# A change to a kernel

A Trainium2 kernel in Tile. Each change is traced through the code before it is run; then its result is given, and at the end why.

## The inputs

From the reference program:

~~~python
kernel_name = 'mk_sandwich_d1_jaxref_r4_2e9ffb'
_drawn_inputs = setup_inputs
def setup_inputs(seed: int=0):
    np.random.seed(seed)
    _w = jnp.asarray
    def _L0_attn_setup():
        import math
        import jax, jax.numpy as jnp
        import numpy as np
        N_HEADS = 16
        D_EMBED = 256
        key = jax.random.key(seed)
        ks = jax.random.split(key, 5)
        b, l, d = (2, 512, D_EMBED)
        return {'x': jax.random.normal(ks[0], (b, l, d), dtype=jnp.float32), 'w_in': jax.random.normal(ks[1], (3 * d, d), dtype=jnp.float32) * 0.02, 'b_in': jax.random.normal(ks[2], (3 * d,), dtype=jnp.float32) * 0.02, 'w_out': jax.random.normal(ks[3], (d, d), dtype=jnp.float32) * 0.02, 'b_out': jax.random.normal(ks[4], (d,), dtype=jnp.float32) * 0.02}
    _L0_attn_in = _L0_attn_setup()
    def _L0_ffn_setup():
        import jax, jax.numpy as jnp
        import numpy as np
        B, S, D, F, E, R = (4, 512, 256, 1024, 8, 4)
        key = jax.random.key(seed)
        ks = jax.random.split(key, 8)
        s_in = 1.0 / np.sqrt(D)
        s_ff = 1.0 / np.sqrt(F)
        return {'hidden_states': jax.random.normal(ks[0], (B, S, D), jnp.float32), 'gate_W': jax.random.normal(ks[1], (E, D), jnp.float32) * s_in, 'gate_b': jnp.zeros((E,), jnp.float32), 'wi_W': jax.random.normal(ks[2], (F, D), jnp.float32) * s_in, 'wi_b': jnp.zeros((F,), jnp.float32), 'wo_W': jax.random.normal(ks[3], (D, F), jnp.float32) * s_ff, 'wo_b': jnp.zeros((D,), jnp.float32), 'lora_A': jax.random.normal(ks[4], (E, R, D), jnp.float32) * s_in, 'lora_B': jax.random.normal(ks[5], (E, F, R), jnp.float32) * 0.02}
    _L0_ffn_in = _L0_ffn_setup()
    _d = {'L0_attn_x': _L0_attn_in['x'], 'L0_attn_w_in': _L0_attn_in['w_in'], 'L0_attn_b_in': _L0_attn_in['b_in'], 'L0_attn_w_out': _L0_attn_in['w_out'], 'L0_attn_b_out': _L0_attn_in['b_out'], 'L0_ffn_gate_W': _L0_ffn_in['gate_W'], 'L0_ffn_gate_b': _L0_ffn_in['gate_b'], 'L0_ffn_wi_W': _L0_ffn_in['wi_W'], 'L0_ffn_wi_b': _L0_ffn_in['wi_b'], 'L0_ffn_wo_W': _L0_ffn_in['wo_W'], 'L0_ffn_wo_b': _L0_ffn_in['wo_b'], 'L0_ffn_lora_A': _L0_ffn_in['lora_A'], 'L0_ffn_lora_B': _L0_ffn_in['lora_B']}
    _x0 = _d['L0_attn_x']
    _d['L0_attn_x'] = jax.random.normal(jax.random.fold_in(jax.random.key(seed), 1), (8, 512, 256), dtype=_x0.dtype)
    del _x0
    return _d
def setup_inputs(seed=0):
    import zlib
    import numpy as np
    out = dict(_drawn_inputs(seed))
    spreads = {'L0_ffn_gate_b': (0.0, 0.1), 'L0_ffn_wi_b': (0.0, 0.1), 'L0_ffn_wo_b': (0.0, 0.1)}
    factors = {}
    for name, (base, spread) in spreads.items():
        noise = np.random.default_rng([zlib.crc32(name.encode()), seed]).standard_normal(out[name].shape)
        drawn = base * np.exp(spread * noise) if base else spread * noise
        out[name] = jnp.asarray(drawn.astype(out[name].dtype))
    for name, factor in factors.items():
        out[name] = (out[name] * factor).astype(out[name].dtype)
    return out
~~~

## The kernel

This version passes the check below.

~~~python
from contextlib import ExitStack
import numpy as np
import concourse.bass as bass
import concourse.tile as tile
from concourse import mybir
from concourse._compat import with_exitstack
from concourse.masks import make_identity
F32 = mybir.dt.float32
F32R = mybir.dt.float32r
AF = mybir.ActivationFunctionType
ALU = mybir.AluOpType
AX = mybir.AxisListType
P = 128
H = 16
HD = 16
NE = 8
R = 4
EPS = 1e-5
SCALE = 0.25
@with_exitstack
def kernel_body(
    ctx: ExitStack,
    tc: tile.TileContext,
    x: bass.AP,
    wqk: bass.AP,
    bqk: bass.AP,
    wv: bass.AP,
    bv: bass.AP,
    wout: bass.AP,
    bout: bass.AP,
    wga: bass.AP,
    gb: bass.AP,
    wi: bass.AP,
    lb: bass.AP,
    low: bass.AP,
    wo: bass.AP,
    wob: bass.AP,
    out: bass.AP,
):
    nc = tc.nc
    B, L, D = x.shape
    NC = L // P
    ND = D // P
    F = wi.shape[2]
    NF = F // P
    NG = 2
    NP = 4
    GA = NE + NE * R
    KL = lb.shape[0]
    ER = NE * R
    const = ctx.enter_context(tc.tile_pool(name="const", bufs=1))
    io = ctx.enter_context(tc.tile_pool(name="io", bufs=3))
    work = ctx.enter_context(tc.tile_pool(name="work", bufs=2))
    unit = ctx.enter_context(tc.tile_pool(name="unit", bufs=2))
    small = ctx.enter_context(tc.tile_pool(name="small", bufs=2))
    ps_s = ctx.enter_context(tc.tile_pool(name="ps_s", bufs=3, space=bass.MemoryType.PSUM))
    ps_w = ctx.enter_context(tc.tile_pool(name="ps_w", bufs=2, space=bass.MemoryType.PSUM))
    def f32(t):
        return t.bitcast(F32)
    xts = {}
    def load_x(b):
        xts[b] = io.tile([P, NC, D], F32, tag="xt", name=f"xt_{b}")
        nc.sync.dma_start(out=xts[b], in_=x[b].rearrange("(p c) d -> p c d", c=NC))
    def split(hi, lo, src, eng):
        if eng is nc.gpsimd:
            eng.tensor_scalar(hi, src, 1.0, 0.0, ALU.mult, ALU.add)
        else:
            eng.tensor_copy(hi, src)
        eng.tensor_tensor(lo, src, f32(hi), ALU.subtract)
    def flat(t):
        n = len(t.shape) - 1
        if n == 1:
            return t
        names = "abcdef"[:n]
        return t.rearrange(f"p {' '.join(names)} -> p ({' '.join(names)})")
    def weight(name, src, eng, scale=None):
        hi = const.tile(list(src.shape), F32R, tag=f"{name}h", name=f"{name}h")
        lo = const.tile(list(src.shape), F32R, tag=f"{name}l", name=f"{name}l")
        fs, fh, fl = flat(src), flat(hi), flat(lo)
        n = fs.shape[1]
        for i in range(0, n, 1024):
            m = min(1024, n - i)
            t = work.tile([P, 1024], F32, tag="xn", name=f"{name}_{i}")
            nc.sync.dma_start(out=t[:, :m], in_=fs[:, i : i + m])
            split(fh[:, i : i + m], fl[:, i : i + m], t[:, :m], eng)
        return hi, lo
    def on_all_partitions(name, src):
        t = const.tile([P, src.shape[0]], F32, tag=name, name=name)
        nc.sync.dma_start(out=t, in_=src.partition_broadcast(P))
        return t
    load_x(0)
    wqk_h = const.tile([P, ND, 2, NG, P], F32R, tag="wqkh", name="wqkh")
    wqk_l = const.tile([P, ND, 2, NG, P], F32R, tag="wqkl", name="wqkl")
    wqk_f = work.tile([P, ND, 2, NG, P], F32, tag="xn", name="wqk_f")
    for dc in range(ND):
        nc.sync.dma_start(out=wqk_f[:, dc], in_=wqk[:, dc])
    bqk_sb = const.tile([P, 2, NG], F32, tag="bqk", name="bqk")
    nc.sync.dma_start(out=bqk_sb, in_=bqk)
    for dc in range(ND):
        q_f, k_f = flat(wqk_f[:, dc, 0]), flat(wqk_f[:, dc, 1])
        nc.vector.tensor_scalar(q_f, q_f, SCALE, None, ALU.mult)
        split(flat(wqk_h[:, dc]), flat(wqk_l[:, dc]), flat(wqk_f[:, dc]), nc.vector)
    nc.vector.tensor_scalar(bqk_sb[:, 0], bqk_sb[:, 0], SCALE, None, ALU.mult)
    ident = const.tile([P, P], F32, tag="ident", name="ident")
    make_identity(nc, ident)
    mhalf = const.tile([P, NC], F32, tag="mhalf", name="mhalf")
    nc.gpsimd.memset(mhalf, -0.5)
    rank = const.tile([P, NE], F32, tag="rank", name="rank")
    for e in range(NE):
        nc.gpsimd.memset(rank[:, e : e + 1], float(NE - e))
    wv_h, wv_l = weight("wv", wv, nc.gpsimd)
    bv_sb = on_all_partitions("bv", bv)
    load_x(1)
    late = {}
    def late_weights():
        late["wout"] = weight("wout", wout, nc.gpsimd)
        late["bout"] = on_all_partitions("bout", bout)
        yield
        t = work.tile([P, ND, GA], F32, tag="xn", name="wga_f")
        nc.sync.dma_start(out=t, in_=wga)
        wga_hl = const.tile([P, ND, 2, GA], F32R, tag="wga", name="wga")
        nc.vector.tensor_copy(wga_hl[:, :, 0], t)
        nc.vector.tensor_tensor(wga_hl[:, :, 1], t, f32(wga_hl[:, :, 0]), ALU.subtract)
        late["wga"] = wga_hl
        late["gb"] = on_all_partitions("gb", gb)
        yield
        t = work.tile([P, F], F32, tag="xn", name="lb_f")
        nc.sync.dma_start(out=t[:KL], in_=lb)
        low_sb = const.tile([P, 1], F32, tag="low", name="low")
        nc.sync.dma_start(out=low_sb[:KL], in_=low)
        lbs = const.tile([P, F], F32R, tag="lbs", name="lbs")
        hi = work.tile([P, F], F32R, tag="xn", name="lb_h")
        nc.vector.tensor_copy(hi[:KL], t[:KL])
        nc.vector.scalar_tensor_tensor(
            lbs[:KL], f32(hi[:KL]), low_sb[:KL], t[:KL], ALU.mult, ALU.add
        )
        late["lbs"] = lbs
        yield
        late["wi"] = weight("wi", wi, nc.gpsimd)
        yield
        late["wo"] = weight("wo", wo, nc.gpsimd)
        late["wob"] = on_all_partitions("wob", wob)
        yield
    axs_sb = []
    for i in range(2):
        t = const.tile([P, 2 * P], F32R, tag=f"axs{i}", name=f"axs{i}")
        nc.vector.memset(f32(t[3 * ER : 4 * ER]), 1.0)
        axs_sb.append(t)
    def split_ps(hi, lo, ps, how, bias=None, relu=False):
        func = AF.Relu if relu else AF.Identity
        kw = {} if bias is None else {"bias": bias}
        if how == "A":
            nc.scalar.activation(hi, ps, func, **kw)
            if relu:
                nc.vector.scalar_tensor_tensor(lo, ps, 0.0, f32(hi), ALU.max, ALU.subtract)
            elif bias is None:
                nc.vector.tensor_tensor(lo, ps, f32(hi), ALU.subtract)
            else:
                nc.vector.scalar_tensor_tensor(lo, ps, bias, f32(hi), ALU.add, ALU.subtract)
        else:
            full = work.tile(list(ps.shape), F32, tag="full", name="full", bufs=3)
            nc.scalar.activation(full, ps, func, **kw)
            nc.gpsimd.tensor_scalar(hi, full, 1.0, 0.0, ALU.mult, ALU.add)
            nc.gpsimd.tensor_tensor(lo, full, f32(hi), ALU.subtract)
    def layernorm(src, n, pool, tag, name):
        st = small.tile([P, NC, nc.vector.BN_STATS_DIM], F32, tag="st", name=f"st_{name}")
        mv = small.tile([P, NC, nc.vector.BN_AGGR_DIM], F32, tag="mv", name=f"mv_{name}")
        for c in range(n):
            nc.vector.bn_stats(st[:, c, :], src[:, c, :])
            nc.vector.bn_aggr(mv[:, c, :], st[:, c, :])
        yield
        nr = small.tile([P, 2, NC], F32, tag="nr", name=f"nr_{name}")
        nc.gpsimd.tensor_scalar(nr[:, 1, :n], mv[:, :n, 1], 1.0, EPS, ALU.mult, ALU.add)
        nc.gpsimd.tensor_tensor(nr[:, 1, :n], nr[:, 1, :n], mhalf[:, :n], ALU.pow)
        nc.gpsimd.tensor_scalar(nr[:, 0, :n], mv[:, :n, 0], -1.0, 0.0, ALU.mult, ALU.add)
        dst = pool.tile([P, n, D], F32, tag=tag, name=f"ln_{name}")
        for c in range(n):
            nc.gpsimd.tensor_scalar(
                dst[:, c, :], src[:, c, :], nr[:, 0, c : c + 1], nr[:, 1, c : c + 1],
                ALU.add, ALU.mult,
            )
        yield
        return dst
    def transposed(src, name):
        ps = ps_w.tile([P, ND, 2 * P], F32, tag="ps", name=f"pst_{name}")
        for dc in range(ND):
            for c in range(2):
                nc.tensor.transpose(
                    ps[:, dc, c * P : (c + 1) * P], src[:, c, dc * P : (dc + 1) * P], ident
                )
        return ps
    def three(ps, wh, wl, xh, xl, start=True, stop=True):
        terms = [
            (w, xx)
            for k in range(len(wh))
            for w, xx in ((wh[k], xh[k]), (wh[k], xl[k]), (wl[k], xh[k]))
        ]
        for i, (w, xx) in enumerate(terms):
            nc.tensor.matmul(
                ps, w, xx, start=start and i == 0, stop=stop and i == len(terms) - 1
            )
    state = [{} for _ in range(B)]
    def project(b):
        st = state[b]
        xn = yield from layernorm(xts[b], NC, work, "xn", f"x_{b}")
        xh = work.tile([P, ND, L], F32R, tag="xnh", name=f"xnh_{b}", bufs=1)
        xl = work.tile([P, ND, L], F32R, tag="xnl", name=f"xnl_{b}", bufs=1)
        for h in range(2):
            ps = transposed(xn[:, 2 * h : 2 * h + 2], f"xn_{b}_{h}")
            toks = slice(h * 2 * P, (h + 1) * 2 * P)
            split_ps(xh[:, :, toks], xl[:, :, toks], ps, HOW["xn"])
            yield
        xhs = [xh[:, dc, :] for dc in range(ND)]
        xls = [xl[:, dc, :] for dc in range(ND)]
        for g in range(NG):
            for t in range(2):
                ps = ps_w.tile([P, L], F32, tag="ps", name=f"psqk_{b}_{g}_{t}")
                three(
                    ps,
                    [wqk_h[:, dc, t, g, :] for dc in range(ND)],
                    [wqk_l[:, dc, t, g, :] for dc in range(ND)],
                    xhs, xls,
                )
                hl = work.tile([P, 2, L], F32R, tag="hl", name=f"hl_{b}_{g}_{t}")
                split_ps(
                    hl[:, 0, :], hl[:, 1, :], ps, HOW["qk"], bias=bqk_sb[:, t, g : g + 1]
                )
                rows = work.tile([P, NP, L], F32R, tag="rows", name=f"rows_{b}_{g}_{t}", bufs=4)
                for i in range(2 * NP):
                    head = f32(hl[HD * i : HD * (i + 1)])
                    for u in range(2):
                        src = (head[:, u : u + 1, :].to_broadcast([HD, 2, L]), head)[t]
                        r0 = 64 * (i % 2) + 32 * u
                        nc.sync.dma_start(
                            out=f32(rows[r0 : r0 + 32, i // 2, :]), in_=src
                        )
                st["qk"[t], g] = rows
                yield
        v = work.tile([P, NC, D], F32, tag="v", name=f"v_{b}")
        for c2 in range(NC // 2):
            ps = ps_w.tile([P, 2, D], F32, tag="ps", name=f"psv_{b}_{c2}")
            for i in range(2):
                cols = slice((2 * c2 + i) * P, (2 * c2 + i + 1) * P)
                three(
                    ps[:, i, :],
                    [a[:, cols] for a in xhs], [a[:, cols] for a in xls],
                    [wv_h[:, dc, :] for dc in range(ND)], [wv_l[:, dc, :] for dc in range(ND)],
                )
                yield
            nc.vector.tensor_tensor(
                v[:, 2 * c2 : 2 * c2 + 2, :], ps,
                bv_sb.unsqueeze(1).to_broadcast([P, 2, D]), ALU.add,
            )
        st["v"] = v
    def scores(b, order):
        st = state[b]
        if "esum" not in st:
            st["esum"] = work.tile([P, NC, H], F32, tag="esum", name=f"esum_{b}")
        esum = st["esum"]
        for g, c in order:
            q, k = st["q", g], st["k", g]
            for j in range(NP):
                sc = ps_s.tile([P, 2, L], F32, tag="sc", name=f"sc_{b}_{g}_{c}_{j}")
                for e in range(2):
                    r0 = 64 * e
                    nc.tensor.matmul(
                        sc[:, e, :],
                        q[r0 : r0 + 64, j, c * P : (c + 1) * P],
                        k[r0 : r0 + 64, j, :],
                        start=True, stop=True,
                    )
                nmax = small.tile([P, 2], F32, tag="nmax", name=f"nmax_{b}_{g}_{c}_{j}", bufs=6)
                nc.vector.tensor_reduce(nmax, sc, AX.X, ALU.max, negate=True)
                for e in range(2):
                    h = 8 * g + 2 * j + e
                    nc.scalar.activation(
                        sc[:, e, :], sc[:, e, :], AF.Exp, bias=nmax[:, e : e + 1],
                        accum_out=esum[:, c, h : h + 1],
                    )
                yield
    def attend_and_feed(b, half):
        st = state[b]
        name = f"{b}_{half}"
        cs = slice(2 * half, 2 * half + 2)
        esum, v = st["esum"][:, cs, :], st["v"][:, cs, :]
        asum = small.tile([P, 2, H], F32, tag="asum", name=f"asum_{name}")
        nc.vector.reciprocal(asum, esum)
        nc.vector.tensor_mul(asum, esum, asum)
        o = unit.tile([P, 2, D], F32, tag="o", name=f"o_{name}")
        nc.gpsimd.tensor_tensor(
            o.rearrange("p c (h d) -> p (c h) d", d=HD),
            v.rearrange("p c (h d) -> p (c h) d", d=HD),
            asum.rearrange("p c h -> p (c h)").unsqueeze(2).to_broadcast([P, 2 * H, HD]),
            ALU.mult,
        )
        yield
        ps = transposed(o, f"o_{name}")
        oh = unit.tile([P, ND, 2 * P], F32R, tag="oh", name=f"oh_{name}")
        ol = unit.tile([P, ND, 2 * P], F32R, tag="ol", name=f"ol_{name}")
        split_ps(flat(oh), flat(ol), flat(ps), HOW["o"])
        yield
        wout_h, wout_l = late["wout"]
        y = unit.tile([P, 2, D], F32, tag="y", name=f"y_{name}")
        ps = ps_w.tile([P, 2, D], F32, tag="ps", name=f"psy_{name}")
        for i in range(2):
            cols = slice(i * P, (i + 1) * P)
            three(
                ps[:, i, :],
                [oh[:, dc, cols] for dc in range(ND)],
                [ol[:, dc, cols] for dc in range(ND)],
                [wout_h[:, dc, :] for dc in range(ND)],
                [wout_l[:, dc, :] for dc in range(ND)],
            )
            yield
        nc.vector.tensor_tensor(
            y, ps, late["bout"].unsqueeze(1).to_broadcast([P, 2, D]), ALU.add
        )
        x1 = yield from layernorm(y, 2, unit, "x1", f"y_{name}")
        nc.gpsimd.tensor_tensor(x1, xts[b][:, cs], x1, ALU.add)
        yield
        x2 = yield from layernorm(x1, 2, unit, "x2", f"x1_{name}")
        ps = transposed(x2, f"x2_{name}")
        xh = unit.tile([P, ND, 2 * P], F32R, tag="x2h", name=f"x2h_{name}")
        xl = unit.tile([P, ND, 2 * P], F32R, tag="x2l", name=f"x2l_{name}")
        split_ps(flat(xh), flat(xl), flat(ps), HOW["x2"])
        yield
        wga_hl = late["wga"]
        psg = ps_w.tile([P, 2, 2, GA], F32, tag="ps", name=f"psg_{name}")
        for c in range(2):
            cols = slice(c * P, (c + 1) * P)
            for dc in range(ND):
                nc.tensor.matmul(
                    psg[:, c], xh[:, dc, cols], wga_hl[:, dc], start=(dc == 0), stop=False
                )
                nc.tensor.matmul(
                    psg[:, c, 0], xl[:, dc, cols], wga_hl[:, dc, 0],
                    start=False, stop=(dc == ND - 1),
                )
        yield
        ga = small.tile([P, 2, GA], F32, tag="ga", name=f"ga_{name}")
        nc.vector.tensor_reduce(ga, psg.rearrange("p c t m -> p c m t"), AX.X, ALU.add)
        lg = small.tile([P, 2, NE], F32, tag="lg", name=f"lg_{name}")
        nc.vector.tensor_add(
            lg, ga[:, :, :NE], late["gb"].unsqueeze(1).to_broadcast([P, 2, NE])
        )
        best = small.tile([P, 2], F32, tag="best", name=f"best_{name}")
        nc.vector.tensor_reduce(best, lg, AX.X, ALU.max)
        nc.vector.tensor_tensor(
            lg, lg, best.unsqueeze(2).to_broadcast([P, 2, NE]), ALU.is_equal
        )
        nc.vector.tensor_mul(lg, lg, rank.unsqueeze(1).to_broadcast([P, 2, NE]))
        first = small.tile([P, 2], F32, tag="first", name=f"first_{name}")
        nc.vector.tensor_reduce(first, lg, AX.X, ALU.max)
        nc.vector.tensor_tensor(
            lg, lg, first.unsqueeze(2).to_broadcast([P, 2, NE]), ALU.is_equal
        )
        ax = small.tile([P, 2, ER], F32, tag="ax", name=f"ax_{name}")
        nc.vector.tensor_tensor(
            ax.rearrange("p c (e r) -> p c e r", r=R),
            ga[:, :, NE:].rearrange("p c (e r) -> p c e r", r=R),
            lg.unsqueeze(3).to_broadcast([P, 2, NE, R]),
            ALU.mult,
        )
        ax3 = small.tile([P, 2, 3, ER], F32R, tag="ax3", name=f"ax3_{name}")
        nc.vector.tensor_copy(ax3[:, :, 0], ax)
        nc.vector.tensor_copy(ax3[:, :, 1], ax)
        nc.vector.tensor_tensor(ax3[:, :, 2], ax, f32(ax3[:, :, 0]), ALU.subtract)
        yield
        psa = ps_w.tile([P, 2 * P], F32, tag="ps", name=f"psa_{name}")
        for c in range(2):
            nc.tensor.transpose(
                psa[: 3 * ER, c * P : (c + 1) * P],
                f32(ax3[:, c]).rearrange("p t m -> p (t m)"), ident,
            )
        axs = axs_sb[half]
        nc.scalar.activation(axs[: 3 * ER], psa[: 3 * ER], AF.Copy)
        yield
        (wi_h, wi_l), (wo_h, wo_l), lbs = late["wi"], late["wo"], late["lbs"]
        hh, hl = [], []
        for f2 in range(NF // 2):
            ps = ps_w.tile([P, 2, 2 * P], F32, tag="ps", name=f"psh_{name}_{f2}")
            for i in range(2):
                fs = slice((2 * f2 + i) * P, (2 * f2 + i + 1) * P)
                three(
                    ps[:, i, :],
                    [wi_h[:, dc, fs] for dc in range(ND)],
                    [wi_l[:, dc, fs] for dc in range(ND)],
                    [xh[:, dc, :] for dc in range(ND)],
                    [xl[:, dc, :] for dc in range(ND)],
                    stop=False,
                )
                nc.tensor.matmul(ps[:, i, :], lbs[:KL, fs], axs[:KL], start=False, stop=True)
                yield
            a = work.tile([P, 2, 2 * P], F32R, tag="hTh", name=f"hTh_{name}_{f2}", bufs=5)
            c = work.tile([P, 2, 2 * P], F32R, tag="hTl", name=f"hTl_{name}_{f2}", bufs=5)
            split_ps(flat(a), flat(c), flat(ps), HOW["h"][f2], relu=True)
            for i in range(2):
                hh.append(a[:, i])
                hl.append(c[:, i])
        yield
        z = unit.tile([P, 2, D], F32, tag="z", name=f"z_{name}")
        ps = ps_w.tile([P, 2, D], F32, tag="ps", name=f"psz_{name}")
        for i in range(2):
            cols = slice(i * P, (i + 1) * P)
            for f0 in range(0, NF, 2):
                three(
                    ps[:, i, :],
                    [hh[f][:, cols] for f in range(f0, f0 + 2)],
                    [hl[f][:, cols] for f in range(f0, f0 + 2)],
                    [wo_h[:, f, :] for f in range(f0, f0 + 2)],
                    [wo_l[:, f, :] for f in range(f0, f0 + 2)],
                    start=(f0 == 0), stop=(f0 == NF - 2),
                )
                yield
        nc.vector.tensor_tensor(
            z, ps, late["wob"].unsqueeze(1).to_broadcast([P, 2, D]), ALU.add
        )
        res = yield from layernorm(z, 2, unit, "res", f"z_{name}")
        nc.gpsimd.tensor_tensor(res, x1, res, ALU.add)
        nc.sync.dma_start(
            out=out[b].rearrange("(p c) d -> p c d", c=NC)[:, cs], in_=res
        )
        yield
    per = NG * NC * NP
    streams = []
    def stream(steps, n, t0, t1):
        streams.append([steps, n, t0, t1, 0])
    def advance(t):
        for s in streams:
            steps, n, t0, t1, done = s
            while s[4] < n * min(1.0, (t - t0) / (t1 - t0)):
                s[4] += 1
                next(steps, None)
    units = []
    def unit_after(b, half):
        steps = attend_and_feed(b, half)
        units.append(steps)
        if len(units) > 2:
            for _ in units[-3]:
                pass
        yield from steps
    for _ in project(0):
        pass
    stream(late_weights(), 6, *[w for w in WIN["late"]])
    for b in range(B):
        t = per * b
        if b + 1 < B:
            stream(project(b + 1), 15, t + WIN["project"][0], t + WIN["project"][1])
        last = b == B - 1
        for half in range(2):
            w0, w1 = WIN["last" if last else "attend"][half]
            stream(unit_after(b, half), 34, t + w0, t + w1)
    for b in range(B):
        if b + 2 < B:
            load_x(b + 2)
        if b < B - 1:
            order = [(g, c) for g in range(NG) for c in range(NC)]
        else:
            order = [(g, c) for h in range(2) for g in range(NG) for c in range(2 * h, 2 * h + 2)]
        for i, _ in enumerate(scores(b, order)):
            advance(per * b + i + 1)
    for i in range(2 * per):
        advance(per * B + i)
    for s in streams:
        for _ in s[0]:
            pass
WIN = {
    "late": (0, 20),
    "project": (1, 28),
    "attend": ((32, 56), (40, 64)),
    "last": ((16, 33), (32, 52)),
}
HOW = {"xn": "A", "qk": "B", "o": "B", "x2": "A", "h": "BBBB"}
def _k_major(w):
    n, k = w.shape
    return w.T.reshape(k // P, P, n).transpose(1, 0, 2)
def _laid_out(L0_attn_x, L0_attn_w_in, L0_attn_b_in, L0_attn_w_out, L0_attn_b_out,
              L0_ffn_gate_W, L0_ffn_gate_b, L0_ffn_wi_W, L0_ffn_wi_b, L0_ffn_wo_W, L0_ffn_wo_b,
              L0_ffn_lora_A, L0_ffn_lora_B):
    D = L0_attn_x.shape[-1]
    F = L0_ffn_wi_W.shape[0]
    w_in = L0_attn_w_in.reshape(H, 3, HD, D)
    b_in = L0_attn_b_in.reshape(H, 3, HD)
    wqk = w_in[:, :2].swapaxes(0, 1)
    bqk = b_in[:, :2].swapaxes(0, 1).reshape(2, 2, P)
    lb = L0_ffn_lora_B.transpose(0, 2, 1).reshape(-1, F)
    low = np.zeros((3 * NE * R + 2, 1), np.float32)
    low[NE * R : 2 * NE * R] = -1
    low[-1] = -1
    return {
        "x": L0_attn_x,
        "wqk": _k_major(wqk.reshape(-1, D)).reshape(P, D // P, 2, 2, P),
        "bqk": bqk.transpose(2, 0, 1),
        "wv": _k_major(w_in[:, 2].reshape(-1, D)),
        "bv": b_in[:, 2].reshape(-1),
        "wout": _k_major(L0_attn_w_out),
        "bout": L0_attn_b_out,
        "wga": _k_major(np.concatenate([L0_ffn_gate_W, L0_ffn_lora_A.reshape(-1, D)])),
        "gb": L0_ffn_gate_b,
        "wi": _k_major(L0_ffn_wi_W),
        "lb": np.concatenate([lb, lb, lb, L0_ffn_wi_b[None], L0_ffn_wi_b[None]]),
        "low": low,
        "wo": _k_major(L0_ffn_wo_W),
        "wob": L0_ffn_wo_b,
    }
def kernel(**inputs):
    import concourse.bacc as bacc
    from concourse.bass_utils import run_bass_kernel_spmd
    nc = bacc.Bacc("TRN2", target_bir_lowering=False, num_devices=1)
    arrays, args = {}, []
    for name, a in _laid_out(**{k: np.asarray(v) for k, v in inputs.items()}).items():
        a = np.ascontiguousarray(a)
        arrays[f"in_{name}"] = a
        args.append(
            nc.dram_tensor(
                f"in_{name}", a.shape, mybir.dt.from_np(a.dtype), kind="ExternalInput"
            ).ap()
        )
    args.append(
        nc.dram_tensor("out", arrays["in_x"].shape, F32, kind="ExternalOutput").ap()
    )
    with tile.TileContext(nc) as tc:
        kernel_body(tc, *args)
    return run_bass_kernel_spmd(nc, [arrays], core_ids=[0]).results[0]["out"]
~~~

## The check

Each version is built for the chip and then run in the instruction-level simulator with its race detector on. The run must end, and the outputs must be finite and agree with the reference within bounds. A version can fail by a data race, a semaphore race, a deadlock, NaN or inf, wrong values, a read of memory that it has not written, or a refusal by the build. The simulator fills memory that was never written with NaN and refuses most reads of bytes that still belong to an earlier tile. Tile gives a tile its slot at its first write; tiles of one tag take their slots in the order in which the code first writes them, while other ready work may be reordered; a deadlock over slots is found when the kernel is built.

## Change 1, to the kernel above

~~~diff
--- before.py
+++ after.py
@@ -49,7 +49,7 @@
     KL = lb.shape[0]
     ER = NE * R
     const = ctx.enter_context(tc.tile_pool(name="const", bufs=1))
-    io = ctx.enter_context(tc.tile_pool(name="io", bufs=3))
+    io = ctx.enter_context(tc.tile_pool(name="io", bufs=XB))
     work = ctx.enter_context(tc.tile_pool(name="work", bufs=2))
     unit = ctx.enter_context(tc.tile_pool(name="unit", bufs=2))
     small = ctx.enter_context(tc.tile_pool(name="small", bufs=2))
@@ -200,7 +200,7 @@
                 ps, w, xx, start=start and i == 0, stop=stop and i == len(terms) - 1
             )
     state = [{} for _ in range(B)]
-    def project(b):
+    def prepare(b):
         st = state[b]
         xn = yield from layernorm(xts[b], NC, work, "xn", f"x_{b}")
         xh = work.tile([P, ND, L], F32R, tag="xnh", name=f"xnh_{b}", bufs=1)
@@ -210,74 +210,79 @@
             toks = slice(h * 2 * P, (h + 1) * 2 * P)
             split_ps(xh[:, :, toks], xl[:, :, toks], ps, HOW["xn"])
             yield
-        xhs = [xh[:, dc, :] for dc in range(ND)]
-        xls = [xl[:, dc, :] for dc in range(ND)]
-        for g in range(NG):
-            for t in range(2):
-                ps = ps_w.tile([P, L], F32, tag="ps", name=f"psqk_{b}_{g}_{t}")
-                three(
-                    ps,
-                    [wqk_h[:, dc, t, g, :] for dc in range(ND)],
-                    [wqk_l[:, dc, t, g, :] for dc in range(ND)],
-                    xhs, xls,
-                )
-                hl = work.tile([P, 2, L], F32R, tag="hl", name=f"hl_{b}_{g}_{t}")
-                split_ps(
-                    hl[:, 0, :], hl[:, 1, :], ps, HOW["qk"], bias=bqk_sb[:, t, g : g + 1]
-                )
-                rows = work.tile([P, NP, L], F32R, tag="rows", name=f"rows_{b}_{g}_{t}", bufs=4)
-                for i in range(2 * NP):
-                    head = f32(hl[HD * i : HD * (i + 1)])
-                    for u in range(2):
-                        src = (head[:, u : u + 1, :].to_broadcast([HD, 2, L]), head)[t]
-                        r0 = 64 * (i % 2) + 32 * u
-                        nc.sync.dma_start(
-                            out=f32(rows[r0 : r0 + 32, i // 2, :]), in_=src
-                        )
-                st["qk"[t], g] = rows
-                yield
+        st["xh"] = [xh[:, dc, :] for dc in range(ND)]
+        st["xl"] = [xl[:, dc, :] for dc in range(ND)]
+    def project(b, g):
+        st = state[b]
+        for t in range(2):
+            ps = ps_w.tile([P, L], F32, tag="ps", name=f"psqk_{b}_{g}_{t}")
+            three(
+                ps,
+                [wqk_h[:, dc, t, g, :] for dc in range(ND)],
+                [wqk_l[:, dc, t, g, :] for dc in range(ND)],
+                st["xh"], st["xl"],
+            )
+            hl = work.tile([P, 2, L], F32R, tag="hl", name=f"hl_{b}_{g}_{t}", bufs=HLB)
+            split_ps(
+                hl[:, 0, :], hl[:, 1, :], ps, HOW["qk"], bias=bqk_sb[:, t, g : g + 1]
+            )
+            st["hl", g, t] = hl
+            yield
+    def lay_out(b, p):
+        st = state[b]
+        g, j = divmod(p, NP)
+        for t in range(2):
+            rows = work.tile([P, L], F32R, tag=f"rows{t}", name=f"rows_{b}_{p}_{t}", bufs=RB)
+            for e in range(2):
+                i = 2 * j + e
+                head = f32(st["hl", g, t][HD * i : HD * (i + 1)])
+                for u in range(2):
+                    src = (head[:, u : u + 1, :].to_broadcast([HD, 2, L]), head)[t]
+                    r0 = 64 * e + 32 * u
+                    nc.sync.dma_start(out=f32(rows[r0 : r0 + 32, :]), in_=src)
+            st["qk"[t], p] = rows
+    def values(b):
+        st = state[b]
         v = work.tile([P, NC, D], F32, tag="v", name=f"v_{b}")
+        st["v"] = v
         for c2 in range(NC // 2):
             ps = ps_w.tile([P, 2, D], F32, tag="ps", name=f"psv_{b}_{c2}")
             for i in range(2):
                 cols = slice((2 * c2 + i) * P, (2 * c2 + i + 1) * P)
                 three(
                     ps[:, i, :],
-                    [a[:, cols] for a in xhs], [a[:, cols] for a in xls],
+                    [a[:, cols] for a in st["xh"]], [a[:, cols] for a in st["xl"]],
                     [wv_h[:, dc, :] for dc in range(ND)], [wv_l[:, dc, :] for dc in range(ND)],
                 )
-                yield
+                if i == 0:
+                    yield
             nc.vector.tensor_tensor(
                 v[:, 2 * c2 : 2 * c2 + 2, :], ps,
                 bv_sb.unsqueeze(1).to_broadcast([P, 2, D]), ALU.add,
             )
-        st["v"] = v
+            yield
     def scores(b, order):
         st = state[b]
-        if "esum" not in st:
-            st["esum"] = work.tile([P, NC, H], F32, tag="esum", name=f"esum_{b}")
-        esum = st["esum"]
-        for g, c in order:
-            q, k = st["q", g], st["k", g]
-            for j in range(NP):
-                sc = ps_s.tile([P, 2, L], F32, tag="sc", name=f"sc_{b}_{g}_{c}_{j}")
-                for e in range(2):
-                    r0 = 64 * e
-                    nc.tensor.matmul(
-                        sc[:, e, :],
-                        q[r0 : r0 + 64, j, c * P : (c + 1) * P],
-                        k[r0 : r0 + 64, j, :],
-                        start=True, stop=True,
-                    )
-                nmax = small.tile([P, 2], F32, tag="nmax", name=f"nmax_{b}_{g}_{c}_{j}", bufs=6)
-                nc.vector.tensor_reduce(nmax, sc, AX.X, ALU.max, negate=True)
-                for e in range(2):
-                    h = 8 * g + 2 * j + e
-                    nc.scalar.activation(
-                        sc[:, e, :], sc[:, e, :], AF.Exp, bias=nmax[:, e : e + 1],
-                        accum_out=esum[:, c, h : h + 1],
-                    )
-                yield
+        esum = work.tile([P, NC, H], F32, tag="esum", name=f"esum_{b}")
+        st["esum"] = esum
+        for p, c in order:
+            q, k = st["q", p], st["k", p]
+            sc = ps_s.tile([P, 2, L], F32, tag="sc", name=f"sc_{b}_{p}_{c}")
+            for e in range(2):
+                r0 = 64 * e
+                nc.tensor.matmul(
+                    sc[:, e, :], q[r0 : r0 + 64, c * P : (c + 1) * P], k[r0 : r0 + 64, :],
+                    start=True, stop=True,
+                )
+            nmax = small.tile([P, 2], F32, tag="nmax", name=f"nmax_{b}_{p}_{c}", bufs=6)
+            nc.vector.tensor_reduce(nmax, sc, AX.X, ALU.max, negate=True)
+            for e in range(2):
+                h = 2 * p + e
+                nc.scalar.activation(
+                    sc[:, e, :], sc[:, e, :], AF.Exp, bias=nmax[:, e : e + 1],
+                    accum_out=esum[:, c, h : h + 1],
+                )
+            yield
     def attend_and_feed(b, half):
         st = state[b]
         name = f"{b}_{half}"
@@ -286,7 +291,7 @@
         asum = small.tile([P, 2, H], F32, tag="asum", name=f"asum_{name}")
         nc.vector.reciprocal(asum, esum)
         nc.vector.tensor_mul(asum, esum, asum)
-        o = unit.tile([P, 2, D], F32, tag="o", name=f"o_{name}")
+        o = unit.tile([P, 2, D], F32, tag="o", name=f"o_{name}", bufs=1)
         nc.gpsimd.tensor_tensor(
             o.rearrange("p c (h d) -> p (c h) d", d=HD),
             v.rearrange("p c (h d) -> p (c h) d", d=HD),
@@ -300,7 +305,7 @@
         split_ps(flat(oh), flat(ol), flat(ps), HOW["o"])
         yield
         wout_h, wout_l = late["wout"]
-        y = unit.tile([P, 2, D], F32, tag="y", name=f"y_{name}")
+        y = unit.tile([P, 2, D], F32, tag="y", name=f"y_{name}", bufs=1)
         ps = ps_w.tile([P, 2, D], F32, tag="ps", name=f"psy_{name}")
         for i in range(2):
             cols = slice(i * P, (i + 1) * P)
@@ -398,7 +403,7 @@
                 hh.append(a[:, i])
                 hl.append(c[:, i])
         yield
-        z = unit.tile([P, 2, D], F32, tag="z", name=f"z_{name}")
+        z = unit.tile([P, 2, D], F32, tag="z", name=f"z_{name}", bufs=1)
         ps = ps_w.tile([P, 2, D], F32, tag="ps", name=f"psz_{name}")
         for i in range(2):
             cols = slice(i * P, (i + 1) * P)
@@ -421,12 +426,13 @@
             out=out[b].rearrange("(p c) d -> p c d", c=NC)[:, cs], in_=res
         )
         yield
-    per = NG * NC * NP
+    NPR = H // 2
+    per = NPR * NC
     streams = []
     def stream(steps, n, t0, t1):
         streams.append([steps, n, t0, t1, 0])
     def advance(t):
-        for s in streams:
+        for s in sorted(streams, key=lambda s: s[2]):
             steps, n, t0, t1, done = s
             while s[4] < n * min(1.0, (t - t0) / (t1 - t0)):
                 s[4] += 1
@@ -439,25 +445,47 @@
             for _ in units[-3]:
                 pass
         yield from steps
-    for _ in project(0):
+    def laid_out(b, p):
+        lay_out(b, p)
+        yield
+    for steps in (prepare(0), project(0, 0)):
+        for _ in steps:
+            pass
+    for p in range(NP):
+        lay_out(0, p)
+    for _ in project(0, 1):
         pass
-    stream(late_weights(), 6, *[w for w in WIN["late"]])
+    for p in range(NP, NPR):
+        lay_out(0, p)
+    stream(values(0), 4, *WIN["values0"])
+    stream(late_weights(), 6, *WIN["late"])
     for b in range(B):
         t = per * b
         if b + 1 < B:
-            stream(project(b + 1), 15, t + WIN["project"][0], t + WIN["project"][1])
-        last = b == B - 1
+            w0, w1 = WIN["prepare"]
+            stream(prepare(b + 1), 5, t + w0, t + w1)
+            for g in range(NG):
+                w0, w1 = WIN["project"][g]
+                stream(project(b + 1, g), 3, t + w0, t + w1)
+            w0, w1 = WIN["values"]
+            stream(values(b + 1), 5, t + w0, t + w1)
+            for p in range(NPR):
+                t1 = t + NC * p + WIN["rows"]
+                stream(laid_out(b + 1, p), 1, t1 - 1, t1)
+        w = WIN["last"] if b == B - 1 else WIN["before"] if b == B - 2 else WIN["attend"]
         for half in range(2):
-            w0, w1 = WIN["last" if last else "attend"][half]
-            stream(unit_after(b, half), 34, t + w0, t + w1)
+            stream(unit_after(b, half), 34, t + w[half][0], t + w[half][1])
+    load_x(2)
     for b in range(B):
-        if b + 2 < B:
-            load_x(b + 2)
         if b < B - 1:
-            order = [(g, c) for g in range(NG) for c in range(NC)]
+            order = [(p, c) for p in range(NPR) for c in range(NC)]
         else:
-            order = [(g, c) for h in range(2) for g in range(NG) for c in range(2 * h, 2 * h + 2)]
+            order = [
+                (p, c) for h in range(2) for p in range(NPR) for c in range(2 * h, 2 * h + 2)
+            ]
         for i, _ in enumerate(scores(b, order)):
+            if i == WIN["load"] and 0 < b < B - 2:
+                load_x(b + 2)
             advance(per * b + i + 1)
     for i in range(2 * per):
         advance(per * B + i)
@@ -466,11 +494,20 @@
             pass
 WIN = {
     "late": (0, 20),
-    "project": (1, 28),
-    "attend": ((32, 56), (40, 64)),
-    "last": ((16, 33), (32, 52)),
+    "values0": (0, 4),
+    "prepare": (-8, 2),
+    "project": ((3, 6), (19, 22)),
+    "values": (10, 16),
+    "rows": 7,
+    "load": 16,
+    "attend": ((32, 60), (48, 76)),
+    "before": ((32, 48), (40, 56)),
+    "last": ((16, 40), (32, 52)),
 }
 HOW = {"xn": "A", "qk": "B", "o": "B", "x2": "A", "h": "BBBB"}
+XB = 4
+HLB = 2
+RB = 8
 def _k_major(w):
     n, k = w.shape
     return w.T.reshape(k // P, P, n).transpose(1, 0, 2)
~~~

### Trace

1. The hunks in order:
   - `io` goes from 3 to `XB` = 4 slots for tag `xt`.
   - `project(b)` is split into `prepare(b)` (layernorm, transposes, `xnh`/`xnl`), `project(b, g)` (PSUM tag `ps`, `hl`), `lay_out(b, p)` (tags `rows0`/`rows1`, `RB` = 8) and `values(b)` (tag `ps`, `v`).
   - `scores` indexes head pairs p instead of (g, j).
   - `o`, `y` and `z` drop to one slot.
   - `advance` visits the streams sorted by `s[2]`, which is t0.
   - The prologue runs prepare and project for batch 0 but makes `values(0)` a stream.
   - The loads move, and the windows and constants are new.

2. Space for `io` and the new row tags. Bytes per partition, rounding small tiles to 32:
   - const: wqk 8192, wv 4096, wout 4096, wi 16384, wo 16384, lbs 4096, axs 2048, ident 512, three broadcasts 3072, wga 640, small ones 160. Sum 59680.
   - io: 4 × 4096 = 16384.
   - work: xn 8192, xnh and xnl 8192, full 6144, hl 8192, rows0 and rows1 2 × 8 × 2048 = 32768, v 8192, esum 512, hTh and hTl 20480. Sum 92672.
   - unit: o, y, z 6144, plus seven tags of 4096 = 28672. Sum 34816.
   - small: about 3712.
   - Total 207264 against roughly 208 KiB = 212992, so it fits. PSUM is 3 × 2 + 2 = 8 banks, which also fits.

3. Row layout and score indices. `rows[r0 : r0 + 32, :]` with r0 = 64e + 32u covers partitions 0, 32, 64 and 96 onwards, so all 128 are written. The source is `hl[HD * i : HD * (i + 1)]` with i = 2j + e, the old head. Old rows column i // 2 equals j, and p = 4g + j. For p = 5: g = 1, j = 1, heads 2 and 3 of the group, and h = 2p + e = 10, 11 equals the old 8 + 2 + e. The values agree. DMA shapes are [16, 2, 512] on the source against 32 rows on the destination, the same element count and order as before.

4. Does `lay_out(b+1, p)` come after its `hl` is written and before it is reused? Group 0 window (3, 6), n = 3, gives steps at t = 4, 5, 6. Pair 0 is laid out at 7, then 11, 15, and p = 3 at 19. Group 1, window (19, 22), has its first step at 20 and its last at 22. Pair 4 is at 23 and p = 7 at 35. `hl` has two slots, and group 0's two tiles are last read at 19, before group 1 writes at 20. Closed by `t1 = t + NC * p + WIN["rows"]`.

5. Row slots for a middle batch: pair 0 of b+1 is laid out at 7, while batch b's pair 0 was last used in steps 0 to 3. Pair 7 goes at 35, after pair 7's scores at 28 to 31. For the last batch, its rows are all laid out by t = 35 of batch 6, and nothing follows them. Eight slots hold eight pairs, so this closes.

6. Batch 0, prologue. `prepare(0)` writes `xnh_0` and `xnl_0`, each with `bufs=1`. `project(0, 0)` and `project(0, 1)` read them. `values(0)` has not run; it is only queued by `stream(values(0), 4, *WIN["values0"])`, window (0, 4). Its matmuls use `st["xh"]` and `st["xl"]`, which are `xnh_0` and `xnl_0`. So those two tiles still have readers to come.

7. What happens at the first `advance(1)`? Sorted by t0, `prepare(1)` has t0 = 0 - 8 = -8 and comes first. `values(0)` has t0 = 0. For prepare, n × (t - t0)/(t1 - t0) = 5 × 9/10 = 4.5, so s[4] = 0, 1, 2, 3, 4 all pass and five `next` calls run. The generator has two yields in layernorm and two in the h loop, so the fifth call finishes it. All of `prepare(1)` is therefore emitted before the first matmul of `values(0)`. Then values gets 4 × 1/4 = 1 step.

8. Resources in that emission order, with tag `ps` holding two slots:
   - `pst_xn_1_0` takes one slot by its transposes.
   - `split_ps(..., "A")` reads it and writes `xnh_1`, `xnl_1`. These need the single slots held by `xnh_0`, `xnl_0`.
   - `pst_xn_1_1` takes the other `ps` slot, and its evacuation also writes `xnh_1`.
   - `psv_0_0`, the first tile of `values(0)`, is third in tag `ps` and needs one of those two slots.

9. Can reordering rescue it? Other ready work may move, but `psv_0_0` must be first written after `pst_xn_1_0` and `pst_xn_1_1`, being later in the code in the same tag. Could either transpose tile be freed without `xnh_1`? The only readers of `ps` in branch "A" are `nc.scalar.activation(hi, ps, ...)`, whose output is `xnh_1`, and the subtract, which needs `hi`. Neither can run. The release of `xnh_0` waits for all its accessors, including the matmuls into `psv_0_0` and `psv_0_1`. The cycle is: `xnh_1` write → release of `xnh_0` → `values(0)` matmuls → a `ps` slot → release of `pst_xn_1_0` → `xnh_1` write. Earlier `ps` tiles (`psqk_0_*`) are evacuated independently, so they neither help nor hinder.

10. Is this only batch 0? `values(b+1)` has window (10, 16) and ends by 16. `prepare(b+2)` starts at 32 - 8 = 24 in the same clock. The later batches order the two correctly; only `values0` against `prepare` at -8 overlaps.

11. Remaining places. `st["v"] = v` is set early, while attend begins at 32, or 16 for the last batch, whose values end in the previous period. The x tiles at `XB` = 4 have loads 0, 1, 2 up front, and batch 3 at i = 16 of batch 1, before `prepare(3)` at 64 - 8 = 56. The last load, b = 5, brings batch 7. `o`, `y`, `z` with one slot are each consumed shortly after being written within a unit. None of these is met before step 8.

12. Weighing: the space sum fits and the index remapping is right. The slot cycle in batch 0 does not depend on timing, since both `ps` slots and the single `xnh` slot are bound by code order. The forecast is a deadlock over slots, found while the kernel is built.

Verdict before the run: it deadlocks (chance of passing: 4 in 100).

### Result

The version deadlocked.

~~~text
DeadlockException: Deadlock detected!
Tile xt_4_2097 (needed by I-2098, InstDMACopy from kernel.py::63) is waiting for a slot of tag 'xt' of pool 'io' (bufs=4); all of that tag's slots are held by xt_0_76, xt_1_116, xt_2_285, xt_3_1184.
Tile xnh_1_314 (needed by I-321, InstActivation from kernel.py::153) is waiting for a slot of tag 'xnh' of pool 'work' (bufs=1); all of that tag's slots are held by xnh_0_141.
Tile psv_0_0_331 (needed by I-332, InstMatmult from kernel.py::199) is waiting for a slot of tag 'ps' of pool 'ps_w' (bufs=2); all of that tag's slots are held by pst_xn_1_0_316, pst_xn_1_1_323.
If the tiles on a line above must be live at the same time, raise bufs= for their tag or give some of them another tag.
  line 559, in kernel: with tile.TileContext(nc) as tc:
~~~

## Trying a fix

Step 9 names this cycle. The message confirms it: `xnh_1_314` waits for the one slot held by `xnh_0_141`, while `psv_0_0_331` waits behind `pst_xn_1_0_316` and `pst_xn_1_1_323`. The `xt_4_2097` line follows from it. `values(0)` must be emitted wholly before `prepare(1)`; its window decides that.

~~~diff
--- before.py
+++ after.py
@@ -495,5 +495,5 @@
 WIN = {
     "late": (0, 20),
-    "values0": (0, 4),
+    "values0": (-9, 0),
     "prepare": (-8, 2),
     "project": ((3, 6), (19, 22)),
~~~

With t0 = -9, `values(0)` sorts ahead of `prepare(1)` at -8, and `advance(1)` gives it all four calls, through its last add. No tile is added. One risk remains: `v_2` is emitted at 44, before the last reader of `v_0` at 49, but that product needs no `ps` slot and can move ahead. A pass is likely. Chance of passing: 88 in 100.

The patched version passed the check.

The run confirms that emitting all of `values(0)` before `prepare(1)` cures the fault for the check; the patched version was not run on a chip. The `v_0` and `v_2` order that the forecast doubted also passes, though no run isolated it. The patch gives up spreading the four value steps of batch 0 over the first four score steps, and keeps the rest of the change. Starting `prepare(1)` after those steps is another place to mend. It would also have to end before `project(1, 0)` reads `st["xh"]` at 4, or move the first `project` window.

## Why change 1 failed

Tiles of one tag are first written in code order, and a slot is freed only after the last use of its tile. The check states the order, and the message's list of holders bears out the rest. A reader of a one-slot tile that is emitted after the next tile's writer therefore deadlocks when the work that leads to that writer holds every slot of another tag that the reader needs, and can free none of them before the write. Before change 1, `project(0)` ran to its end in the prologue, values included, so this order held.

On a chip. The build stops while the instructions are being ordered, so no program exists and nothing reaches a chip.

The trace in hindsight. The forecast of a deadlock was right. Steps 6 to 9 decided it, and they hold. The space total recounts to 207264 bytes, and the PSUM count to 8 banks. Step 10's limit to batch 0 is borne out: the patched version changes only `"values0"` and keeps `"prepare": (-8, 2)` for every batch. Step 11 closed the single slots of `o`, `y` and `z` with "each consumed shortly after being written within a unit", without tracing overlapping units. The patched version keeps those slots, which settles that doubt for the check. The same step checked when `v` is set but not its two slots. `v_2` is first written at 44, ahead in the code of the last read of `v_0` at 49. That read needs no `ps` slot, so other ready work can include it, and the pass agrees.

To carry over. When a producer is split into separately scheduled streams, evaluate the first `advance` by hand in its sorted order. Where a tile's reader is emitted after the writer that needs its slot, check that the reader can still run first. It cannot if it needs a slot of a tag, here the PSUM tag `ps`, whose slots are all held by tiles that wait for that writer. Emitting every such reader before the writer, and before the tiles that wait for that writer, is a sure way to avoid this.
